# A change to a kernel

A Trainium2 kernel in Tile. Each change is traced through the code before it is run; then its result is given, and at the end why.

## The inputs

From the reference program:

~~~python
kernel_name = 'mk_macaron_d2_jaxref_r8_13ceb9'
~~~

The reference program's inputs, by name, type and shape:

~~~text
L0_attn_x: float32 [8, 256, 128]
L0_attn_w_qkv: float32 [384, 128]
L0_attn_b_qkv: float32 [384]
L0_attn_w_lepe: float32 [128, 1, 3]
L0_attn_b_lepe: float32 [128]
L0_ffn_router_w: float32 [64, 128]
L0_ffn_w_gate: float32 [64, 128, 96]
L0_ffn_w_up: float32 [64, 128, 96]
L0_ffn_w_down: float32 [64, 96, 128]
L0_ffn_ws_gate_up: float32 [128, 192]
L0_ffn_ws_down: float32 [96, 128]
L1_attn_Wq: float32 [128, 1024]
L1_attn_bq: float32 [1024]
L1_attn_Wk: float32 [128, 1024]
L1_attn_Wv: float32 [128, 1024]
L1_attn_Wproj: float32 [1024, 128]
L1_attn_bproj: float32 [128]
L1_attn_Wr: float32 [128, 160]
L1_attn_br: float32 [160]
L1_attn_b_nd: float32 [10, 128]
L1_ffn_Wg: float32 [128, 8]
L1_ffn_bg: float32 [8]
L1_ffn_W1: float32 [8, 128, 512]
L1_ffn_b1: float32 [8, 512]
L1_ffn_W2: float32 [8, 512, 128]
L1_ffn_b2: float32 [8, 128]
~~~

## The kernel

This version passes the check below. Parts that the changes do not touch are left out, as marked.

~~~python
# ... lines 1 to 3 stand in the diff
import concourse.bass as bass
import concourse.tile as tile
from concourse import mybir
from concourse._compat import with_exitstack
from concourse.masks import make_identity
F32 = mybir.dt.float32
I32 = mybir.dt.int32
AF = mybir.ActivationFunctionType
ALU = mybir.AluOpType
AX = mybir.AxisListType
PSUM = bass.MemoryType.PSUM
DRAM = bass.MemoryType.DRAM
P = 128
T = 2048
NT = T // P
C = 128
NB0 = 8
N0 = 256
H0 = 16
D0 = 8
E0 = 64
# ... lines 25 to 31 stand in the diff
MAXLEN = 128
NEG = -1000000000.0
E1 = 8
FF = 512
XR = C + 2 * E1
NBLK = 2 * T // P + E1 - 1
class Net:
    def __init__(self, ctx, tc, a, out):
        self.tc, self.nc, self.a, self.out = tc, tc.nc, a, out
        self.turn = 0
        nc = self.nc
        self.const = ctx.enter_context(tc.tile_pool(name="const", bufs=1))
        const = self.const
        self.X = const.tile([P, NT, C], F32, name="X")
# ... lines 46 to 48 left out
        self.I = const.tile([P, P], F32, name="I")
        make_identity(nc, self.I)
        self.eps = const.tile([P, 1], F32, name="eps")
        nc.vector.memset(self.eps, 1e-5)
    def evac(self, i, out, in_):
        if i % 2:
            self.nc.scalar.copy(out, in_)
        else:
            self.nc.vector.tensor_copy(out, in_)
    def layernorm(self, pool, psum, tag, xnT, keep=None):
        nc = self.nc
        st = pool.tile([P, NT, 6], F32, name="ln_st")
        mv = pool.tile([P, NT, 2], F32, name="ln_mv")
        for c in range(NT):
            nc.vector.bn_stats(st[:, c, :], self.X[:, c, :])
        for c in range(NT):
            nc.vector.bn_aggr(mv[:, c, :], st[:, c, :])
        rs = pool.tile([P, NT], F32, name="ln_rs")
        nc.scalar.activation(rs, mv[:, :, 1], AF.Sqrt, bias=self.eps)
        nc.vector.reciprocal(rs, rs)
        for q in range(4):
            ps = psum.tile([P, 512], F32, tag=tag, name="ln_ps")
            for k in range(4):
                c = 4 * q + k
                xn = keep(c) if keep is not None else pool.tile([P, C], F32, name="ln_xn", bufs=4)
                nc.vector.tensor_scalar(
                    xn, self.X[:, c, :], mv[:, c, 0:1], rs[:, c : c + 1], ALU.subtract, ALU.mult
                )
                nc.tensor.transpose(ps[:, k * P : (k + 1) * P], xn, self.I)
            self.evac(q, xnT[:, q * 512 : (q + 1) * 512], ps)
    def load_l0(self, pool):
        nc, a = self.nc, self.a
        w = {}
        w["router"] = pool.tile([P, E0], F32, name="w_router")
        nc.scalar.dma_start(w["router"], a["router_t"])
        w["sgu"] = pool.tile([P, 2 * F0], F32, name="w_sgu")
# ... lines 85 to 102 stand in the diff
        nc.scalar.dma_start(w["bqkv"], a["L0_attn_b_qkv"].partition_broadcast(P))
        w["bv"] = pool.tile([P, 1], F32, name="w_bv")
        nc.scalar.dma_start(w["bv"], a["L0_attn_b_qkv"][2 * C : 3 * C].unsqueeze(1))
        w["lepe"] = pool.tile([P, 3], F32, name="w_lepe")
        nc.scalar.dma_start(w["lepe"], a["L0_attn_w_lepe"].rearrange("c o k -> c (o k)"))
        w["blepe"] = pool.tile([P, 1], F32, name="w_blepe")
# ... lines 109 to 213 stand in the diff
                    out=G[:, k, :],
                    out_offset=None,
                    in_=rows[:, :],
# ... lines 217 to 256 stand in the diff
                    py[64 * u : 64 * u + 64, e // 2, :],
                    hT[:, e * CAP : (e + 1) * CAP],
                    w["down"][g][:, e, :],
# ... lines 260 to 300 stand in the diff
        psum = s.enter_context(tc.tile_pool(name="a0_ps", bufs=1, space=PSUM))
# ... lines 302 to 327 stand in the diff
            t = big.tile([P, 2, 2, H0, 32], F32, name=f"QK{i}")
            nc.gpsimd.memset(t, 0.0)
            nc.gpsimd.memset(t[:, :, 1, :, D0 : D0 + 1].squeeze(3), 1.0)
            QK.append(t)
        for i in range(NV):
            t = big.tile([P, 2, H0, 32], F32, name=f"V1{i}")
            nc.gpsimd.memset(t, 0.0)
            nc.gpsimd.memset(t[:, :, :, D0 : D0 + 1].squeeze(3), 1.0)
            V1.append(t)
        def heads_T(qk, which, name):
            dst = pool.tile([P, 4, N0], F32, name=name)
            for u in range(2):
                pt = bank("pth")
                for g in range(4):
                    nc.tensor.transpose(
                        pt[:, g * P : (g + 1) * P],
                        qk[:, u, which, 4 * g : 4 * g + 4, :].rearrange("p h i -> p (h i)"),
                        self.I,
                    )
                nc.scalar.copy(
                    dst[:, :, u * P : (u + 1) * P], pt.rearrange("p (g s) -> p g s", g=4)
                )
            return dst
        F, M, Rs, KTs, QTs, QMs, OTs, les = {}, {}, {}, {}, {}, {}, {}, {}
        def project(b):
# ... lines 353 to 362 stand in the diff
            nc.gpsimd.tensor_scalar(m, f[:, :, 0 : 2 * C], 0.0, None, ALU.min)
            nc.gpsimd.tensor_copy(
                v1[:, :, :, 0:D0], f[:, :, 2 * C :].rearrange("p u (h d) -> p u h d", d=D0)
            )
            F[b], M[b] = f, m
        def exponent(b):
            nc.scalar.activation(M[b], M[b], AF.Exp)
        def rotate(b):
            f, m = F.pop(b), M.pop(b)
            nc.vector.scalar_tensor_tensor(m, f[:, :, 0 : 2 * C], 0.0, m, ALU.max, ALU.add)
            mv = m.rearrange("p u (h i t) -> p u h i t", i=D0 // 2, t=2)
            sh = [P, 2, 2 * H0, D0 // 2]
            r = Rs[b] = [pool.tile(sh, F32, name=f"rope{i}", bufs=1) for i in range(4)]
            for u in range(2):
                one = sh[:1] + sh[2:]
                cos, sin = (w["rope"][:, k, u, :].unsqueeze(1).to_broadcast(one) for k in range(2))
                x1, x2 = mv[:, u, :, :, 0], mv[:, u, :, :, 1]
                for i, (x, y) in enumerate(((x1, cos), (x2, sin), (x1, sin), (x2, cos))):
                    nc.gpsimd.tensor_tensor(r[i][:, u], x, y, ALU.mult)
        def place(b):
            qk, r = QK[b % NQ], Rs.pop(b)
            nc.gpsimd.memset(qk[:, :, 0, :, D0 : D0 + 1].squeeze(3), 0.0)
            qv = qk.rearrange("p u w h i -> p u (w h) i")
            nc.vector.tensor_tensor(qv[:, :, :, 0 : D0 : 2], r[0], r[1], ALU.subtract)
            nc.vector.tensor_tensor(qv[:, :, :, 1 : D0 : 2], r[2], r[3], ALU.add)
# ... lines 388 to 394 stand in the diff
            nc.scalar.activation(vT[:, 1 : N0 + 1], pv[:, 0:N0], AF.Identity, bias=w["bv"])
            le = pool.tile([P, N0], F32, name="le")
            nc.gpsimd.tensor_scalar(
                le, vT[:, 1 : N0 + 1], w["lepe"][:, 1:2], w["blepe"], ALU.mult, ALU.add
# ... lines 399 to 406 left out
        def lepe_add(b):
            le, _ = les.pop(b)
            pl = psum.tile([P, 512], F32, tag="pt", name="pl")
# ... lines 410 to 445 left out
            pt = psum.tile([P, 512], F32, tag="pt", name="ptm")
# ... lines 447 to 471 left out
        def finish(b):
            OT = OTs.pop(b)
            for u in range(2):
                pt = psum.tile([P, H0, 32], F32, tag=("pt", "pa")[u], name="ptb")
# ... lines 476 to 483 left out
                at = pool.tile([P, C], F32, name="at")
# ... lines 485 to 490 left out
                xs = self.X[:, 2 * b + u, :]
                nc.gpsimd.tensor_tensor(xs, xs, at, ALU.add)
        def ready(b, i):
            if i == 0:
                exponent(b + 1)
            elif i == 1:
                rotate(b + 1)
            elif i == 3:
                place(b + 1)
            elif i == 5:
# ... lines 501 to 510 stand in the diff
        for n in range(END + LAG + 5):
            b, i = n // 8, n % 8
            first = (b, i) if n < END else None
            m = n - LAG
            second = (m // 8, m % 8) if 0 <= m < END else None
            out = products(first, second)
# ... lines 517 to 538 left out
            if first:
                if b + 1 < NB0:
                    ready(b, i)
                if i == 1:
                    lepe(b)
                elif i == 3:
# ... lines 545 to 552 stand in the diff
        w["g"] = pool.tile([P, E1], F32, name="w_g")
        nc.scalar.dma_start(w["g"], a["L1_ffn_Wg"])
# ... lines 555 to 560 left out
        for name, op in (("low", ALU.is_gt), ("upto", ALU.is_ge)):
            w[name] = pool.tile([P, E1, E1], F32, name=f"w_{name}")
            nc.gpsimd.memset(w[name], 1.0)
            nc.gpsimd.affine_select(
                out=w[name],
                in_=w[name],
                compare_op=op,
                fill=0.0,
                base=0,
# ... lines 570 to 572 left out
        w["ones"] = pool.tile([P, P], F32, name="w_ones")
# ... lines 574 to 603 left out
        for key, src in (("q", "L1_attn_Wq"), ("k", "L1_attn_Wk"), ("v", "L1_attn_Wv")):
# ... lines 605 to 621 left out
        for j in range(4):
            r = slice(32 * j, 32 * j + NR)
            nc.scalar.dma_start(w["bnd"][r, :], a["b_nd_r"])
            for g in range(4):
                at = (4 * (g % 2) + j) * NR
                nc.scalar.dma_start(
                    w["brp"][r, g : g + 1], a["br_t"][at : at + NR, g // 2 : g // 2 + 1]
                )
        self.w1 = w
    def l1_fill(self, dr):
# ... lines 632 to 658 stand in the diff
        for g in range(G):
            nc.vector.bn_stats(st[:, g, :], X[:, g, :])
        for g in range(G):
            nc.vector.bn_aggr(mv[:, g, :], st[:, g, :])
        rs = pool.tile([P, G], F32, name="rt_rs")
        nc.scalar.activation(rs, mv[:, :, 1], AF.Sqrt, bias=self.eps)
        yield
        nc.vector.reciprocal(rs, rs)
        pt = psum.tile([P, 512], F32, tag=ta, name="rt_t")
        for g in range(G):
            xn = XS[:, g, 0:C]
# ... lines 670 to 676 left out
        pl = psum.tile([P, G, E1], F32, tag=tb, name="rt_l")
        for g in range(G):
            nc.tensor.matmul(pl[:, g, :], xT[:, g * P : (g + 1) * P], w["g"], start=True, stop=True)
        pr = pool.tile(full, F32, name="rt_pr")
# ... lines 681 to 689 left out
        sh = [P, G, E1, E1]
# ... lines 691 to 693 left out
        own = pr.unsqueeze(3).to_broadcast(sh)
# ... lines 695 to 700 left out
        sel = pool.tile(full, F32, name="rt_sel")
        nc.vector.tensor_scalar(sel, rank, 1.5, None, ALU.is_lt)
        pf = psum.tile([P, G + 1, E1], F32, tag=tb, name="rt_f")
# ... lines 704 to 724 left out
        to = pool.tile(full, F32, name="rt_to")
# ... lines 726 to 739 left out
        at = pool.tile([P, G, 2], F32, name="rt_at")
# ... lines 741 to 764 left out
    def apart(self, inst, group):
        key = f"{group}{self.turn}"
        self.tc.declare_no_dep(inst.ins, group=key, reason="rows are distinct")
        self.tc.add_to_no_dep_group(key, inst.ins)
    def l1_experts(self, dr, out=None):
        with ExitStack() as s:
            self._l1_experts(s, dr, out)
    def _l1_experts(self, s, dr, out):
        nc, w = self.nc, self.w1
        big = s.enter_context(self.tc.tile_pool(name="e1_big", bufs=1))
        pool = s.enter_context(self.tc.tile_pool(name="e1", bufs=3))
        psum = s.enter_context(self.tc.tile_pool(name="e1_ps", bufs=2, space=PSUM))
        KF = FF // P
        n = self.taken
        nj = big.tile([P, E1, T // P], F32, name="nj")
        sh = [P, E1, T // P]
# ... lines 781 to 786 left out
        up = big.tile([P, E1, E1], F32, name="up")
        nc.vector.tensor_tensor(up, w["upto"], nb.unsqueeze(1).to_broadcast([P, E1, E1]), ALU.mult)
# ... lines 789 to 791 left out
        sh = [P, NBLK, E1]
# ... lines 793 to 803 left out
        first = big.tile([P, NBLK], F32, name="first")
# ... lines 805 to 820 left out
        nc.vector.tensor_scalar(bad, bad, w["own"], 1.0e6, ALU.is_le, ALU.mult)
        b1 = big.tile([P, NBLK, KF], F32, name="b1")
        bt = big.tile([P, NBLK, KF, E1], F32, name="bt")
        sh = [P, NBLK, KF, E1]
# ... lines 825 to 842 left out
        es, rs, ws = {}, {}, {}
# ... lines 844 to 848 left out
            xb = pool.tile([P, XR], F32, name="xb", bufs=4)
# ... lines 850 to 855 left out
        def turned(i, xb):
            pt = psum.tile([P, P], F32, tag="pt", name="e_t")
            nc.tensor.transpose(pt, xb[:, 0:C], self.I)
            xT = pool.tile([P, P], F32, name="e_xT")
            nc.scalar.copy(xT, pt)
            own = pool.tile([P, 2, E1], F32, name="e_own")
            nc.vector.tensor_tensor(
                own,
                xb[:, C:XR].rearrange("p (k e) -> p k e", k=2),
                is_[:, i, :].unsqueeze(1).to_broadcast([P, 2, E1]),
                ALU.mult,
            )
            wv = pool.tile([P, 2], F32, name="e_wv", bufs=6)
            nc.vector.tensor_reduce(wv, own, AX.X, ALU.add)
            to = pool.tile([P, 1], I32, name="e_to", bufs=6)
            nc.vector.tensor_tensor(to, wv[:, 1:2], bad[:, i : i + 1], ALU.add)
            return xT, wv, to
        def hidden(i, xT, w1):
            h = pool.tile([P, KF, P], F32, name="e_h")
            for half in range(2):
                ph = psum.tile([P, 2, P], F32, tag=f"ph{half}", name="e_ph")
                for kk in range(2):
                    k = 2 * half + kk
                    nc.tensor.matmul(
                        ph[:, kk, :], w1[:, k * P : (k + 1) * P], xT, start=True, stop=True
                    )
                for kk in range(2):
                    k = 2 * half + kk
                    bias = b1[:, i, k : k + 1]
                    if half:
                        nc.vector.tensor_scalar(h[:, k, :], ph[:, kk, :], bias, 0.0, ALU.add, ALU.max)
                    else:
                        nc.scalar.activation(h[:, k, :], ph[:, kk, :], AF.Relu, bias=bias)
            return h
# ... lines 890 to 893 left out
            py = psum.tile([P, C], F32, tag="py", name="e_py")
# ... lines 895 to 916 left out
        for i in range(NBLK + 1):
# ... lines 918 to 921 left out
            if i < NBLK:
                xT, wv, to = tr.pop(i)
# ... lines 924 to 926 left out
            last = (i, h, wv, to)
        ys = dr["y1"].rearrange("(c p k) d -> p c k d", p=P, k=2)
        for q in range(4):
            cs = slice(4 * q, 4 * q + 4)
            yb = big.tile([P, 4, 2, C], F32, name="yb", bufs=2)
            nc.sync.dma_start(yb, ys[:, cs])
            for k in range(2):
                nc.vector.tensor_tensor(self.X[:, cs, :], self.X[:, cs, :], yb[:, :, k, :], ALU.add)
# ... lines 935 to 946 stand in the diff
    def in_turn(groups):
        for n in range(len(groups) + 8):
            for i, g in enumerate(groups):
                if i <= n:
                    next(g, None)
    def l1_attn(self, dr):
        with ExitStack() as s:
            self._l1_attn(s, dr)
    def _l1_attn(self, s, dr):
        nc, tc, w = self.nc, self.tc, self.w1
        gdram = dr["bias"]
        big = s.enter_context(tc.tile_pool(name="a1_big", bufs=1))
        pool = s.enter_context(tc.tile_pool(name="a1", bufs=2))
        psum = s.enter_context(tc.tile_pool(name="a1_ps", bufs=2, space=PSUM))
        xnT = big.tile([P, T], F32, name="a1_xnT")
# ... lines 962 to 983 left out
            pg = [psum.tile([P, 2, 512], F32, tag="ps", name="pg") for _ in range(2)]
# ... lines 985 to 1049 left out
                ps = psum.tile([P, 2, 512], F32, tag="ps", name="ps_s")
# ... lines 1051 to 1063 left out
        def softmax(pss, EX):
            L = pool.tile([P, 4, 3 * P], F32, name="L")
            nm = pool.tile([P, 4, 2], F32, name="nm")
            sm = pool.tile([P, 4, 2], F32, name="sm")
# ... lines 1068 to 1096 left out
        def turned(i, L, PT):
            pt = psum.tile([P, 512], F32, tag="pt", name="pt1")
            for k in range(3):
                nc.tensor.transpose(
                    pt[:, k * P : (k + 1) * P], L[:, i, k * P : (k + 1) * P], self.I
                )
            self.evac(i, PT[:, i, :], pt[:, 0 : 3 * P])
# ... lines 1104 to 1160 left out
        for n in range(N + 1):
            b, q = n // NQ, n % NQ
            if n < N:
# ... lines 1164 to 1166 left out
                L = softmax(pss, EXs.pop(n))
                if n + 1 < N:
                    qk = queries(n + 1)
            if last is not None:
                PT = pool.tile([P, 4, 3 * P], F32, name="PT1")
# ... lines 1172 to 1196 left out
        for _ in range(8):
# ... lines 1198 to 1200 left out
def kernel_body(ctx: ExitStack, tc: tile.TileContext, a, out):
    nc = tc.nc
    net = Net(ctx, tc, a, out)
    dram = ctx.enter_context(tc.tile_pool(name="dram", bufs=1, space=DRAM))
    rows = dram.tile([T + 1, XW], F32, name="rows")
    dr = {
        "bias": [
            [dram.tile([H1 * P, 2 * P], F32, name=f"bias{k}{u}") for u in range(2)]
            for k in range(2)
        ],
# ... lines 1211 to 1229 stand in the diff
_INS = [
    "L0_attn_x", "L0_attn_b_qkv", "L0_attn_w_lepe", "L0_attn_b_lepe",
    "L0_ffn_w_gate", "L0_ffn_w_up", "L0_ffn_w_down", "L0_ffn_ws_gate_up", "L0_ffn_ws_down",
# ... lines 1233 to 1235 left out
def _rope_tables():
    div = np.exp(np.arange(0, D0, 2, dtype=np.float32) * np.float32(-np.log(10000.0) / D0))
    ang = np.arange(N0, dtype=np.float32)[:, None] * div.astype(np.float32)
# ... lines 1239 to 1265 left out
~~~

## The check

Each version is built for the chip and then run in the instruction-level simulator with its race detector on. The run must end, and the outputs must be finite and agree with the reference within bounds. A version can fail by a data race, a semaphore race, a deadlock, NaN or inf, wrong values, a read of memory that it has not written, or a refusal by the build. The simulator fills memory that was never written with NaN and refuses most reads of bytes that still belong to an earlier tile. Tile gives a tile its slot at its first write; tiles of one tag take their slots in the order in which the code first writes them, while other ready work may be reordered; a deadlock over slots is found when the kernel is built. The race detector takes semaphore waits and drains, with what follows from them, as order. Queue order serves between TensorE's matmuls and transposes, except in the row-tile case below; on another engine it does not order a compute instruction's write after an earlier compute instruction's read, whatever the distance. It also counts as data races, when nothing orders them, two engines on one PSUM bank and 32-partition quadrant, reads included; two matmuls from different row tiles of one tiling mode into one bank and quadrant; and two Pool instructions in which different Q7 cores both read or both write the same 16 partitions, the cores being counted from each operand's start partition. A wait on an engine's compute instruction covers its earlier compute instructions. Most reads of SBUF or PSUM bytes last written under another tensor's name are refused, padding included.

## Change 1, to the kernel above

~~~diff
--- before.py
+++ after.py
@@ -1,3 +1,4 @@
+import itertools
 import math
 from contextlib import ExitStack
 import numpy as np
@@ -25,7 +26,8 @@
 K0 = 8
 F0 = 96
 CAP = 64
-XW = C + E0
+LARGE = 12582912.0
+XW = C + 2 * E0
 H1 = 16
 DQ = 64
 NR = 10
@@ -85,18 +87,6 @@
         nc.scalar.dma_start(w["sgu"], a["L0_ffn_ws_gate_up"])
         w["sdown"] = pool.tile([F0, C], F32, name="w_sdown")
         nc.scalar.dma_start(w["sdown"], a["L0_ffn_ws_down"])
-        w["gate"], w["up"], w["down"] = [], [], []
-        for g in range(8):
-            es = slice(8 * g, 8 * g + 8)
-            for key, src, rows, cols in (
-                ("gate", "L0_ffn_w_gate", P, F0),
-                ("up", "L0_ffn_w_up", P, F0),
-                ("down", "L0_ffn_w_down", F0, C),
-            ):
-                t = pool.tile([rows, 8, cols], F32, name=f"w_{key}{g}")
-                eng = nc.scalar if key == "up" else nc.sync
-                eng.dma_start(t, a[src][es].rearrange("e d f -> d e f"))
-                w[key].append(t)
         w["qkv"] = pool.tile([P, 3 * C], F32, name="w_qkv")
         nc.scalar.dma_start(w["qkv"], a["qkv_t"])
         w["bqkv"] = pool.tile([P, 3 * C], F32, name="w_bqkv")
@@ -109,105 +99,80 @@
         nc.scalar.dma_start(w["blepe"], a["L0_attn_b_lepe"].unsqueeze(1))
         w["rope"] = pool.tile([P, 2, 2, D0 // 2], F32, name="w_rope")
         nc.scalar.dma_start(w["rope"], a["rope"])
-        w["iota"] = pool.tile([P, T], F32, name="w_iota")
-        nc.gpsimd.iota(
-            w["iota"], [[1, T]], base=0, channel_multiplier=0, allow_small_or_imprecise_dtypes=True
+        self.zero = self.const.tile([P, K0 * C], F32, name="zeros")
+        nc.gpsimd.memset(self.zero, 0.0)
+        for name, base, step in (("rev", T, -1), ("t8", -1, K0)):
+            w[name] = pool.tile([P, NT], F32, name=f"w_{name}")
+            nc.gpsimd.iota(
+                w[name],
+                [[P * step, NT]],
+                base=base,
+                channel_multiplier=step,
+                allow_small_or_imprecise_dtypes=True,
+            )
+        w["eighth"] = pool.tile([P, P], F32, name="w_eighth")
+        nc.gpsimd.memset(w["eighth"], 0.125)
+        w["notless"] = pool.tile([P, P], F32, name="w_notless")
+        nc.gpsimd.memset(w["notless"], -0.125)
+        nc.gpsimd.affine_select(
+            out=w["notless"],
+            in_=w["notless"],
+            compare_op=ALU.is_ge,
+            fill=0.0,
+            base=0,
+            pattern=[[-1, P]],
+            channel_multiplier=1,
         )
-        w["rev"] = pool.tile([P, NT], F32, name="w_rev")
-        nc.gpsimd.iota(
-            w["rev"], [[-P, NT]], base=T, channel_multiplier=-1, allow_small_or_imprecise_dtypes=True
+        w["go"] = pool.tile([P, 4, E0], F32, name="w_go")
+        nc.gpsimd.memset(w["go"], 1.0)
+        nc.gpsimd.memset(w["go"][:, :, 0:1], 0.0)
+        w["same"] = pool.tile([P, 16], F32, name="w_same")
+        nc.vector.tensor_reduce(
+            w["same"], self.I.rearrange("p (b e) -> p e b", b=8), AX.X, ALU.add
         )
+        w["put"] = pool.tile([P, 184], F32, name="w_put")
+        nc.gpsimd.memset(w["put"], 0.0)
+        for u in range(2):
+            nc.vector.tensor_reduce(
+                w["put"][:, 56 + 64 * u : 64 + 64 * u], self.I.rearrange("p (b e) -> p b e", b=8), AX.X, ALU.add
+            )
         self.w0 = w
-    def l0_ffn(self, rows):
+    def load_experts(self, pool):
+        nc, a, w = self.nc, self.a, self.w0
+        w["gate"], w["up"], w["down"] = [], [], []
+        for g in range(8):
+            es = slice(8 * g, 8 * g + 8)
+            for key, src, rows, cols in (
+                ("gate", "L0_ffn_w_gate", P, F0),
+                ("up", "L0_ffn_w_up", P, F0),
+                ("down", "L0_ffn_w_down", F0, C),
+            ):
+                t = pool.tile([rows, 8, cols], F32, name=f"w_{key}{g}")
+                nc.sync.dma_start(t, a[src][es].rearrange("e d f -> d e f"))
+                w[key].append(t)
+    def clear(self, y):
+        yv = y.rearrange("(c p k) d -> p c (k d)", p=P, k=K0)
+        for c in range(0, NT, 2):
+            self.nc.sync.dma_start(
+                yv[:, c : c + 2], self.zero.unsqueeze(1).to_broadcast([P, 2, K0 * C])
+            )
+            yield
+    def l0_ffn(self, rows, y8):
         with ExitStack() as s:
-            self._l0_ffn(s, rows)
-    def _l0_ffn(self, s, rows):
+            self._l0_ffn(s, rows, y8)
+        self.turn += 1
+    def _l0_ffn(self, s, rows, y8):
         nc, tc, w = self.nc, self.tc, self.w0
         big = s.enter_context(tc.tile_pool(name="f0_big", bufs=1))
+        psum = s.enter_context(tc.tile_pool(name="f0_ps", bufs=1, space=PSUM))
+        xnT = big.tile([P, T], F32, name="f0_xnT")
+        toki = big.tile([P, E0 // 2], I32, name="toki")
+        with ExitStack() as s2:
+            self.l0_lists(s2, psum, xnT, toki, rows)
+        psy = s.enter_context(tc.tile_pool(name="f0_psy", bufs=4, space=PSUM))
         pool = s.enter_context(tc.tile_pool(name="f0", bufs=2))
-        psum = s.enter_context(tc.tile_pool(name="f0_ps", bufs=1, space=PSUM))
-        xg = big.tile([P, NT, XW], F32, name="xg")
-        xnT = big.tile([P, T], F32, name="f0_xnT")
-        self.layernorm(pool, psum, "pt", xnT, keep=lambda c: xg[:, c, 0:C])
-        out_rows = rows[0:T, :].rearrange("(c p) k -> p c k", p=P)
-        nc.sync.dma_start(out_rows[:, :, 0:C], xg[:, :, 0:C])
-        pr = big.tile([P, NT, E0], F32, name="pr")
-        for h, tag in ((0, "pg"), (1, "pu")):
-            cs = slice(8 * h, 8 * h + 8)
-            pl = psum.tile([P, 8, E0], F32, tag=tag, name="pl")
-            for k in range(8):
-                c = 8 * h + k
-                nc.tensor.matmul(
-                    pl[:, k, :], xnT[:, c * P : (c + 1) * P], w["router"], start=True, stop=True
-                )
-            mx = pool.tile([P, 8], F32, name="mx")
-            nc.vector.tensor_reduce(mx, pl, AX.X, ALU.max)
-            nc.vector.tensor_tensor(
-                pr[:, cs, :], pl, mx.unsqueeze(2).to_broadcast([P, 8, E0]), ALU.subtract
-            )
-            nc.scalar.activation(pr[:, cs, :], pr[:, cs, :], AF.Exp)
-            sm = pool.tile([P, 8], F32, name="sm")
-            nc.vector.tensor_reduce(sm, pr[:, cs, :], AX.X, ALU.add)
-            nc.vector.reciprocal(sm, sm)
-            nc.vector.tensor_tensor(
-                pr[:, cs, :], pr[:, cs, :], sm.unsqueeze(2).to_broadcast([P, 8, E0]), ALU.mult
-            )
-        top = big.tile([P, NT, 8], F32, name="top")
-        rest = big.tile([P, NT, E0], F32, name="rest")
-        for c in range(NT):
-            nc.vector.max(top[:, c, :], pr[:, c, :])
-            nc.vector.match_replace(rest[:, c, :], top[:, c, :], pr[:, c, :], -1.0)
-        nc.vector.tensor_scalar(rest, rest, 0.0, None, ALU.is_lt)
-        keys = big.tile([P, NT, E0], F32, name="keys")
-        nc.vector.tensor_tensor(
-            keys, rest, w["rev"].unsqueeze(2).to_broadcast([P, NT, E0]), ALU.mult
-        )
-        s8 = pool.tile([P, NT], F32, name="s8")
-        nc.vector.tensor_reduce(s8, top, AX.X, ALU.add)
-        nc.vector.reciprocal(s8, s8)
-        nc.vector.tensor_tensor(rest, rest, pr, ALU.mult)
-        nc.vector.tensor_tensor(
-            xg[:, :, C:XW], rest, s8.unsqueeze(2).to_broadcast([P, NT, E0]), ALU.mult
-        )
-        nc.sync.dma_start(out_rows[:, :, C:XW], xg[:, :, C:XW])
-        keyT = big.tile([E0, T], F32, name="keyT")
-        for q in range(4):
-            pk = psum.tile([P, 512], F32, tag="py" if q % 2 else "pt", name="pk")
-            for k in range(4):
-                nc.tensor.transpose(pk[0:E0, k * P : (k + 1) * P], keys[:, 4 * q + k, :], self.I)
-            self.evac(q, keyT[:, q * 512 : (q + 1) * 512], pk[0:E0, :])
-        first = big.tile([E0, 2, CAP], F32, name="first")
-        for r in range(CAP // 8):
-            best = first[:, 0, 8 * r : 8 * r + 8]
-            nc.vector.max(best, keyT)
-            if r < CAP // 8 - 1:
-                nc.vector.match_replace(keyT, best, keyT, 0.0)
-        nc.vector.tensor_copy(first[:, 1, :], first[:, 0, :])
-        pf = psum.tile([P, 512], F32, tag="pt", name="pf")
-        nc.tensor.transpose(
-            pf[:, 0:E0], first.rearrange("e u c -> e (u c)"), self.I[0:E0, 0:E0]
-        )
-        tok = big.tile([P, E0 // 2], F32, name="tok")
-        pfv = pf[:, 0:E0].rearrange("p (j u) -> p u j", u=2)
-        for u in range(2):
-            r = slice(64 * u, 64 * u + 64)
-            nc.vector.tensor_scalar(tok[r, :], pfv[r, u, :], -1.0, float(T), ALU.mult, ALU.add)
-        toki = big.tile([P, E0 // 2], I32, name="toki")
-        nc.vector.tensor_copy(toki, tok)
-        acc = psum.tile([P, 4, 512], F32, name="acc")
-        for tb in range(4):
-            ts = slice(tb * 512, (tb + 1) * 512)
-            pg = psum.tile([P, 512], F32, tag="pg", name="spg")
-            pu = psum.tile([P, 512], F32, tag="pu", name="spu")
-            nc.tensor.matmul(pg[0:F0, :], w["sgu"][:, 0:F0], xnT[:, ts], start=True, stop=True)
-            nc.tensor.matmul(pu[0:F0, :], w["sgu"][:, F0:], xnT[:, ts], start=True, stop=True)
-            sg = pool.tile([F0, 512], F32, name="sg")
-            nc.scalar.activation(sg, pg[0:F0, :], AF.Silu)
-            hT = pool.tile([F0, 512], F32, name="hT")
-            nc.vector.tensor_tensor(hT, sg, pu[0:F0, :], ALU.mult)
-            nc.tensor.matmul(acc[:, tb, :], w["sdown"], hT, start=True, stop=False)
         def gathered(g):
-            G = pool.tile([P, 4, XW], F32, name="G", bufs=3)
+            G = pool.tile([P, 4, XW], F32, name="G", bufs=4)
             for k in range(4):
                 j = 4 * g + k
                 nc.gpsimd.indirect_dma_start(
@@ -217,40 +182,37 @@
                     in_offset=bass.IndirectOffsetOnAxis(ap=toki[:, j : j + 1], axis=0),
                 )
             return G
-        def selects(g):
-            S = []
-            for k in range(4):
-                t = pool.tile([P, T], F32, name="S", bufs=4)
-                j = 4 * g + k
-                eng = nc.gpsimd if k == 3 else nc.vector
-                eng.tensor_scalar(t, w["iota"], tok[:, j : j + 1], None, ALU.is_equal)
-                S.append(t)
-            return S
-        def experts(g, G):
-            pt = psum.tile([P, 512], F32, tag="pt", name="ptx")
+        def turned(g, G):
+            pt = psum.tile([P, 512], F32, tag="pt", name="ptx", bufs=2)
             for k in range(4):
                 nc.tensor.transpose(pt[:, k * P : (k + 1) * P], G[:, k, 0:C], self.I)
             xb = pool.tile([P, 512], F32, name="xb")
             nc.scalar.copy(xb, pt)
             Gf = G.rearrange("p k x -> p (k x)")
-            wc = pool.tile([P, 4], F32, name="wc")
+            wc = pool.tile([P, 4], F32, name="wc", bufs=4)
+            to = pool.tile([P, 4], I32, name="to", bufs=4)
             for u in range(2):
                 r = slice(64 * u, 64 * u + 64)
-                at = C + 8 * g + u
-                nc.vector.tensor_copy(wc[r, :], Gf[r, at : at + 3 * (XW + 2) + 1 : XW + 2])
+                for k, t in enumerate((wc, to)):
+                    at = C + k * E0 + 8 * g + u
+                    nc.vector.tensor_copy(t[r, :], Gf[r, at : at + 3 * (XW + 2) + 1 : XW + 2])
+            return xb, wc, to
+        def hidden(g, xb):
             pg = psum.tile([P, 512], F32, tag="pg", name="epg")
             pu = psum.tile([P, 512], F32, tag="pu", name="epu")
-            for e in range(8):
-                cs = slice(e * CAP, (e + 1) * CAP)
-                nc.tensor.matmul(pg[0:F0, cs], w["gate"][g][:, e, :], xb[:, cs], start=True, stop=True)
-            for e in range(8):
-                cs = slice(e * CAP, (e + 1) * CAP)
-                nc.tensor.matmul(pu[0:F0, cs], w["up"][g][:, e, :], xb[:, cs], start=True, stop=True)
+            for ps, key in ((pg, "gate"), (pu, "up")):
+                for e in range(8):
+                    cs = slice(e * CAP, (e + 1) * CAP)
+                    nc.tensor.matmul(ps[0:F0, cs], w[key][g][:, e, :], xb[:, cs], start=True, stop=True)
+            return gated(pg, pu)
+        def gated(pg, pu):
             sg = pool.tile([F0, 512], F32, name="sg")
             nc.scalar.activation(sg, pg[0:F0, :], AF.Silu)
             hT = pool.tile([F0, 512], F32, name="hT")
             nc.vector.tensor_tensor(hT, sg, pu[0:F0, :], ALU.mult)
-            py = psum.tile([P, 4, C], F32, tag="py", name="py")
+            return hT
+        def results(g, hT, wc, to):
+            py = psy.tile([P, 4, C], F32, tag="py", name="py")
             for e in range(8):
                 u = e % 2
                 nc.tensor.matmul(
@@ -260,41 +222,195 @@
                     start=True,
                     stop=True,
                 )
-            y = pool.tile([P, 4, C], F32, name="y")
+            y = pool.tile([P, 4, C], F32, name="y", bufs=3)
             nc.vector.tensor_tensor(y, py, wc.unsqueeze(2).to_broadcast([P, 4, C]), ALU.mult)
-            return y
-        def combine(g, y, S):
             for k in range(4):
-                for tb in range(4):
+                i = nc.gpsimd.indirect_dma_start(
+                    out=y8[:, :],
+                    out_offset=bass.IndirectOffsetOnAxis(ap=to[:, k : k + 1], axis=0),
+                    in_=y[:, k, :],
+                    in_offset=None,
+                    bounds_check=K0 * T - 1,
+                    oob_is_err=False,
+                )
+                self.apart(i, "y8")
+        def shared(q):
+            ts = slice(q * 512, (q + 1) * 512)
+            pg = psum.tile([P, 512], F32, tag="pg", name="spg")
+            pu = psum.tile([P, 512], F32, tag="pu", name="spu")
+            nc.tensor.matmul(pg[0:F0, :], w["sgu"][:, 0:F0], xnT[:, ts], start=True, stop=True)
+            nc.tensor.matmul(pu[0:F0, :], w["sgu"][:, F0:], xnT[:, ts], start=True, stop=True)
+            hT = gated(pg, pu)
+            yield
+            ps = psy.tile([P, 4, C], F32, tag="py", name="psh")
+            for k in range(4):
+                nc.tensor.matmul(
+                    ps[:, k, :], hT[:, k * P : (k + 1) * P], w["sdown"], start=True, stop=True
+                )
+            xs = self.X[:, 4 * q : 4 * q + 4, :]
+            nc.vector.scalar_tensor_tensor(xs, ps, 0.5, xs, ALU.mult, ALU.add)
+        GA = 4
+        Gs = {g: gathered(g) for g in range(GA)}
+        turn, hid = {}, {}
+        aside = None
+        for n in range(8 + 2):
+            if n < 8:
+                turn[n] = turned(n, Gs.pop(n))
+            if aside is not None:
+                next(aside, None)
+            if 0 <= n - 1 < 8:
+                hid[n - 1] = hidden(n - 1, turn[n - 1][0])
+            if n % 2 == 0 and n < 8:
+                aside = shared(n // 2)
+                next(aside)
+            if n >= 2:
+                _, wc, to = turn.pop(n - 2)
+                results(n - 2, hid.pop(n - 2), wc, to)
+            if n + GA < 8:
+                Gs[n + GA] = gathered(n + GA)
+    def l0_lists(self, s, psum, xnT, toki, rows):
+        nc, tc, w = self.nc, self.tc, self.w0
+        big = s.enter_context(tc.tile_pool(name="l0_big", bufs=1))
+        pool = s.enter_context(tc.tile_pool(name="l0", bufs=2))
+        out_rows = rows[0:T, :].rearrange("(c p) k -> p c k", p=P)
+        st = big.tile([P, NT, 6], F32, name="st")
+        mv = big.tile([P, NT, 2], F32, name="mv")
+        for c in range(NT):
+            nc.vector.bn_stats(st[:, c, :], self.X[:, c, :])
+        for c in range(NT):
+            nc.vector.bn_aggr(mv[:, c, :], st[:, c, :])
+        rs = big.tile([P, NT], F32, name="rs")
+        nc.scalar.activation(rs, mv[:, :, 1], AF.Sqrt, bias=self.eps)
+        nc.vector.reciprocal(rs, rs)
+        upto = big.tile([P, NT, E0], F32, name="upto")
+        psf = s.enter_context(tc.tile_pool(name="l0_ps", bufs=1, space=PSUM))
+        found = psf.tile([P, 4, 512], F32, name="found")
+        def quarter(q):
+            cs = slice(4 * q, 4 * q + 4)
+            full = [P, 4, E0]
+            xg = pool.tile([P, 4, XW], F32, name="xg", bufs=3)
+            pt = psum.tile([P, 512], F32, tag="pt", name="pt", bufs=2)
+            for k in range(4):
+                c = 4 * q + k
+                nc.vector.tensor_scalar(
+                    xg[:, k, 0:C], self.X[:, c, :], mv[:, c, 0:1], rs[:, c : c + 1],
+                    ALU.subtract, ALU.mult,
+                )
+                nc.tensor.transpose(pt[:, k * P : (k + 1) * P], xg[:, k, 0:C], self.I)
+            xs = xnT[:, q * 512 : (q + 1) * 512]
+            nc.scalar.copy(xs, pt)
+            yield
+            pl = psum.tile(full, F32, tag="pg", name="pl")
+            for k in range(4):
+                nc.tensor.matmul(
+                    pl[:, k, :], xs[:, k * P : (k + 1) * P], w["router"], start=True, stop=True
+                )
+            mx = pool.tile([P, 4], F32, name="mx")
+            nc.vector.tensor_reduce(mx, pl, AX.X, ALU.max)
+            pr = pool.tile(full, F32, name="pr", bufs=3)
+            nc.vector.tensor_tensor(pr, pl, mx.unsqueeze(2).to_broadcast(full), ALU.subtract)
+            nc.scalar.activation(pr, pr, AF.Exp)
+            yield
+            top = pool.tile([P, 4, 8], F32, name="top")
+            rest = pool.tile(full, F32, name="rest")
+            for k in range(4):
+                nc.vector.max(top[:, k, :], pr[:, k, :])
+                nc.vector.match_replace(rest[:, k, :], top[:, k, :], pr[:, k, :], -1.0)
+            sel = pool.tile(full, F32, name="sel", bufs=3)
+            nc.vector.tensor_scalar(sel, rest, 0.0, None, ALU.is_lt)
+            for k in range(4):
+                c = 4 * q + k
+                if c:
+                    nc.gpsimd.tensor_tensor(upto[:, c, :], upto[:, c - 1, :], sel[:, k, :], ALU.add)
+                else:
+                    nc.gpsimd.tensor_copy(upto[:, c, :], sel[:, k, :])
+            s8 = pool.tile([P, 4], F32, name="s8")
+            nc.vector.tensor_reduce(s8, top, AX.X, ALU.add)
+            nc.vector.tensor_scalar(s8, s8, 2.0, None, ALU.mult)
+            nc.vector.reciprocal(s8, s8)
+            nc.vector.tensor_tensor(rest, sel, pr, ALU.mult)
+            nc.vector.tensor_tensor(
+                xg[:, :, C : C + E0], rest, s8.unsqueeze(2).to_broadcast(full), ALU.mult
+            )
+            nth = pool.tile(full, F32, name="nth")
+            nc.vector.tensor_tensor_scan(
+                nth.rearrange("p c e -> p (c e)"),
+                w["go"].rearrange("p c e -> p (c e)"),
+                sel.rearrange("p c e -> p (c e)"),
+                0.0,
+                ALU.mult,
+                ALU.add,
+            )
+            nc.gpsimd.tensor_tensor(
+                xg[:, :, C + E0 : XW], nth, w["t8"][:, cs].unsqueeze(2).to_broadcast(full), ALU.add
+            )
+            nc.gpsimd.dma_start(out_rows[:, cs, :], xg)
+            yield
+            pp = psum.tile(full, F32, tag="pu", name="pp")
+            nc.tensor.matmul(pp, w["notless"], sel, start=True, stop=False)
+            nc.tensor.matmul(pp, w["eighth"], upto[:, cs, :], start=False, stop=True)
+            at = pool.tile(full, F32, name="at")
+            nc.vector.scalar_tensor_tensor(at, sel, -125.0, pp, ALU.mult, ALU.add)
+            ab = pool.tile([P, 2] + full[1:], F32, name="ab")
+            nc.vector.tensor_scalar(ab[:, 0], at, -0.4375, LARGE, ALU.add, ALU.add)
+            nc.vector.scalar_tensor_tensor(
+                ab[:, 1], ab[:, 0], -LARGE, at, ALU.add, ALU.subtract
+            )
+            A = pool.tile([P, 16, 8, 16], F32, name="A")
+            B = pool.tile([P, 8] + full[1:], F32, name="B")
+            key = w["rev"][:, cs].unsqueeze(2).to_broadcast(full)
+            for i in range(8):
+                nc.vector.scalar_tensor_tensor(
+                    B[:, i], ab[:, 0], LARGE - 125.0 + i, key, ALU.is_equal, ALU.mult
+                )
+            for i in range(8):
+                nc.vector.tensor_scalar(
+                    A[:, :, i, :],
+                    ab[:, 1].rearrange("p c (g e) -> p (c g) e", e=16),
+                    -0.125 * i,
+                    None,
+                    ALU.is_equal,
+                )
+            yield
+            for k in range(4):
+                c = 4 * q + k
+                for g in range(4):
+                    es = slice(16 * g, 16 * g + 16)
                     nc.tensor.matmul(
-                        acc[:, tb, :],
-                        y[:, k, :],
-                        S[k][:, tb * 512 : (tb + 1) * 512],
-                        start=False,
-                        stop=(g == 7 and k == 3),
+                        found[:, g, 0:P],
+                        A[:, 4 * k + g].rearrange("p b e -> p (b e)"),
+                        B[:, :, k, es],
+                        start=(c == 0),
+                        stop=(c == NT - 1),
                     )
-        Gs = {g: gathered(g) for g in range(2)}
-        y_last = None
-        for g in range(8):
-            if g + 2 < 8:
-                Gs[g + 2] = gathered(g + 2)
-            y = experts(g, Gs.pop(g))
-            if y_last is not None:
-                combine(g - 1, *y_last)
-            y_last = (y, selects(g))
-        combine(7, *y_last)
-        for tb in range(4):
-            ot = pool.tile([P, 512], F32, name="ot")
-            nc.scalar.mul(ot, acc[:, tb, :], 0.5)
-            pt = psum.tile([P, 4, C], F32, tag=("pt", "py", "pg", "pu")[tb], name="pto")
-            for k in range(4):
-                nc.tensor.transpose(pt[:, k, :], ot[:, k * P : (k + 1) * P], self.I)
-            xs = self.X[:, 4 * tb : 4 * tb + 4, :]
-            nc.vector.tensor_tensor(xs, xs, pt, ALU.add)
-    def l0_attn(self):
+        self.in_turn([quarter(q) for q in range(4)])
+        own = big.tile([P, 4, 8, 16], F32, name="own")
+        sh = [P, 4, 8, 16]
+        nc.vector.tensor_tensor(
+            own,
+            found[:, :, 0:P].rearrange("p g (a e) -> p g a e", e=16),
+            w["same"].unsqueeze(1).unsqueeze(1).to_broadcast(sh),
+            ALU.mult,
+        )
+        pf = psum.tile([P, 512], F32, tag="pt", name="pf", bufs=2)
+        for a in range(8):
+            nc.tensor.matmul(
+                pf[:, 0:E0],
+                w["put"][:, 56 - 8 * a : 184 - 8 * a],
+                own[:, :, a, :],
+                start=(a == 0),
+                stop=(a == 7),
+            )
+        tok = big.tile([P, E0 // 2], F32, name="tok")
+        pfv = pf[:, 0:E0].rearrange("p (j u) -> p u j", u=2)
+        for u in range(2):
+            r = slice(64 * u, 64 * u + 64)
+            nc.vector.tensor_scalar(tok[r, :], pfv[r, u, :], -1.0, float(T), ALU.mult, ALU.add)
+        nc.vector.tensor_copy(toki, tok)
+    def l0_attn(self, y8, fills):
         with ExitStack() as s:
-            self._l0_attn(s)
-    def _l0_attn(self, s):
+            self._l0_attn(s, y8, fills)
+    def _l0_attn(self, s, y8, fills):
         nc, tc, w = self.nc, self.tc, self.w0
         big = s.enter_context(tc.tile_pool(name="a0_big", bufs=1))
         pool = s.enter_context(tc.tile_pool(name="a0", bufs=2))
@@ -302,26 +418,46 @@
         scale = 1.0 / math.sqrt(D0)
         def bank(name):
             return psum.tile([P, 512], F32, tag="ps", name=name, bufs=6)
-        xnT = big.tile([P, T], F32, name="a0_xnT")
-        st = pool.tile([P, NT, 6], F32, name="ln_st")
-        mv = pool.tile([P, NT, 2], F32, name="ln_mv")
-        for c in range(NT):
-            nc.vector.bn_stats(st[:, c, :], self.X[:, c, :])
-        for c in range(NT):
-            nc.vector.bn_aggr(mv[:, c, :], st[:, c, :])
-        rs = pool.tile([P, NT], F32, name="ln_rs")
-        nc.scalar.activation(rs, mv[:, :, 1], AF.Sqrt, bias=self.eps)
-        nc.vector.reciprocal(rs, rs)
-        for q in range(4):
-            ps = bank("ln_ps")
-            for k in range(4):
-                c = 4 * q + k
-                xn = pool.tile([P, C], F32, name="ln_xn", bufs=4)
+        y8v = y8.rearrange("(c p k) d -> p c (k d)", p=P, k=K0)
+        ys, lns, xns, xnT = {}, {}, {}, {}
+        def load(c):
+            ys[c] = pool.tile([P, K0 * C], F32, name="y8b")
+            nc.sync.dma_start(ys[c], y8v[:, c])
+        def add(c):
+            t = pool.tile([P, C], F32, name="ysum")
+            y = ys.pop(c).rearrange("p (k d) -> p d k", k=K0)
+            nc.vector.tensor_reduce(t, y, AX.X, ALU.add)
+            xs = self.X[:, c, :]
+            nc.gpsimd.tensor_tensor(xs, xs, t, ALU.add)
+        def norm(b):
+            st = pool.tile([P, 2, 6], F32, name="ln_st")
+            mv = pool.tile([P, 2, 2], F32, name="ln_mv")
+            xs = self.X[:, 2 * b : 2 * b + 2, :]
+            for u in range(2):
+                nc.vector.bn_stats(st[:, u, :], xs[:, u, :])
+            for u in range(2):
+                nc.vector.bn_aggr(mv[:, u, :], st[:, u, :])
+            rs = pool.tile([P, 2], F32, name="ln_rs")
+            nc.scalar.activation(rs, mv[:, :, 1], AF.Sqrt, bias=self.eps)
+            lns[b] = mv, rs
+        def normed(b):
+            mv, rs = lns.pop(b)
+            nc.vector.reciprocal(rs, rs)
+            xs = self.X[:, 2 * b : 2 * b + 2, :]
+            xn = pool.tile([P, 2, C], F32, name="ln_xn")
+            for u in range(2):
                 nc.vector.tensor_scalar(
-                    xn, self.X[:, c, :], mv[:, c, 0:1], rs[:, c : c + 1], ALU.subtract, ALU.mult
-                )
-                nc.tensor.transpose(ps[:, k * P : (k + 1) * P], xn, self.I)
-            nc.scalar.copy(xnT[:, q * 512 : (q + 1) * 512], ps)
+                    xn[:, u, :], xs[:, u, :], mv[:, u, 0:1], rs[:, u : u + 1],
+                    ALU.subtract, ALU.mult,
+                )
+            xns[b] = xn
+        def normed_T(b):
+            xn = xns.pop(b)
+            ps = psum.tile([P, 512], F32, tag="pt", name="ln_ps")
+            for u in range(2):
+                nc.tensor.transpose(ps[:, u * P : (u + 1) * P], xn[:, u, :], self.I)
+            xnT[b] = pool.tile([P, N0], F32, name="a0_xnT", bufs=3)
+            nc.scalar.copy(xnT[b], ps[:, 0:N0])
         NQ, NV = 2, 3
         QK, V1 = [], []
         for i in range(NQ):
@@ -353,10 +489,9 @@
             v1 = V1[b % NV]
             f = pool.tile([P, 2, 3 * C], F32, name="qkv", bufs=1)
             for u in range(2):
-                c = 2 * b + u
                 pq = bank("pq")
                 nc.tensor.matmul(
-                    pq[:, 0 : 3 * C], xnT[:, c * P : (c + 1) * P], w["qkv"], start=True, stop=True
+                    pq[:, 0 : 3 * C], xnT[b][:, u * P : (u + 1) * P], w["qkv"], start=True, stop=True
                 )
                 nc.vector.tensor_tensor(f[:, u, :], pq[:, 0 : 3 * C], w["bqkv"], ALU.add)
             m = pool.tile([P, 2, 2 * C], F32, name="elu", bufs=1)
@@ -388,7 +523,7 @@
         def lepe(b):
             pv = psum.tile([P, 512], F32, tag="pt", name="pv")
             nc.tensor.matmul(
-                pv[:, 0:N0], w["qkv"][:, 2 * C :], xnT[:, b * N0 : (b + 1) * N0], start=True, stop=True
+                pv[:, 0:N0], w["qkv"][:, 2 * C :], xnT.pop(b), start=True, stop=True
             )
             vT = pool.tile([P, N0 + 2], F32, name="vT")
             nc.gpsimd.memset(vT[:, 0 : N0 + 2 : N0 + 1], 0.0)
@@ -501,10 +636,21 @@
                 KTs[b + 1] = heads_T(QK[(b + 1) % NQ], 1, "KT")
             elif i == 6:
                 QTs[b + 1] = heads_T(QK[(b + 1) % NQ], 0, "QT")
-        project(0)
-        for i in range(7):
+        for c in range(2):
+            load(c)
+        for b in range(2):
+            for c in range(2 * b, 2 * b + 2):
+                add(c)
+                load(c + 2)
+            norm(b)
+            normed(b)
+            normed_T(b)
+            project(b)
+            if b == 0:
+                for i in range(4):
+                    ready(-1, i)
+        for i in range(4, 7):
             ready(-1, i)
-        project(1)
         LAG = 4
         END = 8 * NB0
         PTs = {}
@@ -545,8 +691,22 @@
                     lepe_sum(b)
                 elif i == 5:
                     lepe_add(b)
-                elif i == 6 and b + 2 < NB0:
-                    project(b + 2)
+                if b + 2 < NB0:
+                    if i < 2:
+                        c = 2 * b + 4 + i
+                        add(c)
+                        if c + 2 < NT:
+                            load(c + 2)
+                    elif i == 2:
+                        norm(b + 2)
+                    elif i == 3:
+                        normed(b + 2)
+                    elif i == 4:
+                        normed_T(b + 2)
+                    elif i == 6:
+                        project(b + 2)
+                if n % 2 == 0:
+                    next(fills, None)
     def load_l1(self, pool):
         nc, a = self.nc, self.a
         w = {}
@@ -632,27 +792,36 @@
         nc = self.nc
         neg = self.const.tile([P, P], F32, name="neg")
         nc.gpsimd.memset(neg, NEG)
-        zero = self.const.tile([P, XR], F32, name="zeros")
-        nc.gpsimd.memset(zero, 0.0)
         for row in dr["bias"]:
             for t in row:
                 nc.sync.dma_start(
                     bass.AP(t.tensor, t.offset, [[2 * P, P], [2 * P * P, H1], [1, P]]),
                     neg.unsqueeze(1).to_broadcast([P, H1, P]),
                 )
+                yield
         for e in range(E1):
             nc.sync.dma_start(
                 dr["x1"][e * T : (e + 1) * T].rearrange("(k p) x -> p k x", p=P),
-                zero.unsqueeze(1).to_broadcast([P, T // P, XR]),
-            )
+                self.zero[:, 0:XR].unsqueeze(1).to_broadcast([P, T // P, XR]),
+            )
+            yield
     def l1_begin(self, pool):
         self.taken = pool.tile([P, E1], F32, name="taken", bufs=2)
         self.nc.vector.memset(self.taken, 0.0)
-    def l1_route(self, cs, pool, psum, ta, tb, dr):
+    def l1_route(self, cs, pool, psum, ta, tb, dr, y8=None):
         nc, tc, w = self.nc, self.tc, self.w1
         G, c0 = len(cs), cs[0]
         full = [P, G, E1]
         X = self.X[:, c0 : c0 + G, :]
+        if y8 is not None:
+            y = pool.tile([P, G, K0, C], F32, name="y8g", bufs=2)
+            nc.sync.dma_start(
+                y, y8.rearrange("(c p k) d -> p c k d", p=P, k=K0)[:, c0 : c0 + G]
+            )
+            ps = psum.tile([P, G, C], F32, tag=ta, name="y8s")
+            for k in range(K0):
+                nc.tensor.matmul(ps, self.I, y[:, :, k, :], start=(k == 0), stop=(k == K0 - 1))
+            nc.vector.tensor_tensor(X, X, ps, ALU.add)
         XS = pool.tile([P, G, XR], F32, name="XS")
         st = pool.tile([P, G, 6], F32, name="rt_st")
         mv = pool.tile([P, G, 2], F32, name="rt_mv")
@@ -935,12 +1104,13 @@
             if out is not None:
                 nc.scalar.dma_start(out[:, cs, :], self.X[:, cs, :])
         self.turn += 1
-    def l1_ffn_route(self, dr):
+    def l1_ffn_route(self, dr, y8):
         with ExitStack() as s:
             pool = s.enter_context(self.tc.tile_pool(name="r1", bufs=4))
             psum = s.enter_context(self.tc.tile_pool(name="r1_ps", bufs=4, space=PSUM))
             groups = [
-                self.l1_route(range(4 * q, 4 * q + 4), pool, psum, "a", "b", dr) for q in range(4)
+                self.l1_route(range(4 * q, 4 * q + 4), pool, psum, "a", "b", dr, y8)
+                for q in range(4)
             ]
             self.in_turn(groups)
     @staticmethod
@@ -1211,19 +1381,24 @@
         "x1": dram.tile([E1 * T, XR], F32, name="x1"),
         "y1": dram.tile([2 * T, C], F32, name="y1"),
     }
+    y8 = [dram.tile([K0 * T, C], F32, name=f"y8{k}") for k in range(2)]
     with ExitStack() as s:
-        net.load_l0(s.enter_context(tc.tile_pool(name="w0", bufs=1)))
-        zero = net.const.tile([1, XW], F32, name="zero")
-        nc.vector.memset(zero, 0.0)
-        nc.scalar.dma_start(rows[T : T + 1, :], zero)
-        net.l0_ffn(rows)
-        net.l1_fill(dr)
-        net.l0_attn()
-        net.l0_ffn(rows)
+        pool = s.enter_context(tc.tile_pool(name="w0", bufs=1))
+        net.load_l0(pool)
+        none = net.const.tile([1, XW], F32, name="none")
+        nc.vector.memset(none, 0.0)
+        nc.vector.memset(none[:, C + E0 :], 1.0e6)
+        nc.scalar.dma_start(rows[T : T + 1, :], none)
+        for _ in net.clear(y8[0]):
+            pass
+        net.load_experts(pool)
+        net.l0_ffn(rows, y8[0])
+        net.l0_attn(y8[0], itertools.chain(net.clear(y8[1]), net.l1_fill(dr)))
+        net.l0_ffn(rows, y8[1])
     with ExitStack() as s:
         net.load_l1(s.enter_context(tc.tile_pool(name="w1", bufs=1)))
         net.l1_begin(net.const)
-        net.l1_ffn_route(dr)
+        net.l1_ffn_route(dr, y8[1])
         net.l1_experts(dr)
         net.l1_attn(dr)
         net.l1_experts(dr, out.rearrange("b (u p) c -> p (b u) c", p=P))
~~~

### Trace

**Step 1. Hunks in order.**
- `itertools`, `LARGE = 12582912.0`, and `XW = C + 2 * E0`, which is 256.
- `load_l0`: the expert weights move to `load_experts`. `w["iota"]` goes. New are `zeros`, `t8`, `eighth`, `notless`, `go`, `same` and `put`.
- `clear` writes zeros to `y8` by DMA.
- `_l0_ffn` scatters expert rows to `y8` instead of accumulating one-hot matmuls. Its PSUM tags are `pt`(2), `pg`, `pu` and `py`(4).
- `l0_lists` builds the expert lists by counting, in a 4-bank tile `found`.
- `_l0_attn`: each chunk of `y8` is loaded, added to X and normed per block. `xnT` becomes a dict with 3 slots. `fills` is advanced in the loop.
- `l1_fill` becomes a generator. `l1_route` sums `y8[1]` into X through PSUM. `kernel_body` is rewired.

**Step 2. Constants.** `notless[p, j]` keeps -0.125 where p - j >= 0, else 0. `rev` is T - 128c - p. `t8` is 8(128c + p) - 1. `same[p, e]` is 1 where p % 16 == e. `put[p, 56 + 64u + b]` is 1 where p // 16 == b; its `memset` over 184 columns comes first under the same name. Nothing is left unwritten.

**Step 3. Does the rank come out right?** The first matmul into `pp` gives -1/8 of the selected tokens p >= j in tile c. The second gives +1/8 of all selected through tile c, since `upto` sums tiles per partition. So `pp` is rank/8, exclusive.
`at` is rank/8 - 125 for a selected token and rank/8 otherwise.
For rank 0: -125.4375 + 12582912 = 12582786.5625, which rounds to 12582787, the constant `LARGE - 125.0 + 0`. For rank 7: -124.5625 gives 12582787.4375, again 12582787. Rank 8 gives -124.4375, hence 12582788.
`ab[:, 1]` is floor - at, exactly -i/8. All constants lie below 2^24, so they are exact in fp32. Unselected tokens have floor >= 0 and match no B. Ranks of 64 and above give -117 or more and match none. Capacity is respected.

**Step 4. `found` and `pf`.** `A[:, 4k+g]` has columns (b, e). `B[:, :, k, es]` has (a, e'), 128 columns. Each g has its own 2 KiB bank, so the four open groups do not clear one another. The Trainium skill's PSUM page makes a start clear only its own bank and quadrants.
`start=(c == 0)` must come first: `in_turn` brings q0 to its last segment at n=4, and q1, q2 and q3 at 5, 6 and 7. Closed by the order in `in_turn`.
`own` keeps e == e'. For a=0, columns 56:184 of `put` send b to row 64u + b; for a=7, 0:128 sends it to 64u + 56 + b. Row 64u + rank, column expert: the layout `pfv` expects. An empty slot gives key 0, so tok = 2048, the `none` row.

**Step 5. Slots in `l0_lists`.** `xg` has 3: at n=2, q0, q1 and q2 hold one each. q0's last use is the DMA in its third segment, at n=2, before q3 writes at n=3. `sel` and `pr` span two segments with 3 slots. A and B have 2, and the older group's last segment precedes the next group's fourth. PSUM: pt 2 + pg 1 + pu 1 + found 4 = 8. After `s2` closes, `psy` takes 4. It fits.

**Step 6. Weights and destinations.** `pr` is unnormalised, but dividing by twice the sum of the top eight cancels that and supplies the half. `go` zeroes the scan at e=0 of every chunk, so `nth` runs 1..8 over the selected. `nth + t8` gives 8t..8t+7, distinct. The -1 possible at token 0 belongs to an unselected expert and is never gathered for it.
`turned`: the last index is 192+56+1+774 = 1023, inside 1024. The stride of 258 moves one chunk and two experts. An empty slot gives 1e6, beyond `bounds_check=K0 * T - 1`, with `oob_is_err=False`. `none` gets both memsets before its DMA.

**Step 7. Slots in the expert loop: a deadlock on `hT`?** The default is 2. Order: s0, h0, h1, s1. At n=2, h0 and h1 are live while `next(aside)` wants s1, and `results(0)` comes later in code. So s1 waits for h0.
What does `results(0)` need? h0, `wc`, `to` and a `py` slot. In `py` the order is psh0, py0, psh1, so py0 does not wait on s1. On TensorE, `spg` and `spu` precede it but need only pg and pu, which h1's gating has freed. The matmuls of `results(0)` run, h0 is released, and s1 is written. At n=4, h2, h3 and s2 repeat this. A stall, no cycle.
G has 4 slots, and `gathered(n + GA)` follows `turned(n)`. `xb` has two live. `wc` and `to` have three live of 4. Shared blocks finish at n=1, 3, 5 and 7.

**Step 8. `y8` ordering.** The scatters are exempt from order only against their own group, keyed by `turn`, which rises after each `l0_ffn`. Their rows are distinct by step 6. Clears and readers are outside the group, so tracked dependencies remain. Dropped pairs leave rows that `clear` zeroed. `y8[1]` is cleared through `fills`: 8 + 4 + 8 = 20 items against 32 even trips of n below 64, so all are issued. `x1` and `bias` fills are covered too.

**Step 9. Attention.** Loads 0 and 1, then add 0, load 2, and so on; two `y8b` slots, each freed by the preceding add. Block b=0 of the loop adds 4 and 5; b=5 adds 14 and 15 and loads nothing. `norm(b + 2)` at i=2 follows both adds; `normed_T` at 4 precedes `project` at 6. `xnT.pop(b)` at i=1 comes after `project(b)`, with at most three live. `project(1)` reuses the single `qkv` and `elu` slots after `rotate(0)`. `ln_ps` takes the single `pt` bank and is copied out at once; how `ptm` is held lies in omitted lines.

**Step 10. `l1_route`.** `y8s` is one bank, 512 columns, eight accumulating matmuls with the identity, start only at k=0. Tag `a` has 4 slots, each drained before the same group's `rt_t`. `y8g` takes 32 KiB after `w0` is closed. X is updated before `bn_stats`.

**Step 11. Operand legality.** Vector operations have at most one PSUM input (`pp`, `ps`, `pl`, `found`, `pf`, `py` or `pu` in the list and expert code). Pool touches SBUF only. The 2-D output against a 3-D moving operand has equal counts, 128 and 64; the Trainium skill does not say how the builder compares shapes. Space in attention grows about 3 KiB in its pools and 4 KiB in const, while `w0` loses about 5 KiB.

**Step 12. Weighing.** No traced place fails. The riskiest new access is the unordered scatter to `y8`; the distinct 8t + nth - 1 rows, made by the scan over `go`, close it. What remains is the tight `hT` slots, the hidden `pt` use and the matmul shapes. The forecast is a pass.

Verdict before the run: it passes the check (chance of passing: 80 in 100).

### Result

The version passed the check. It also gave the right result on a Trainium2 chip.

## Why change 1 passed

A near version was refused by the build:

~~~text
ValueError: I-331: Engine Pool is invalid for TensorScalarPtr instruction. Must be DVE. A scalar_tensor_tensor runs only on the Vector engine (DVE), and the compiler refuses the program. Use nc.vector.scalar_tensor_tensor
  line 170, in _l0_ffn: self.l0_lists(s2, psum, xnT, toki, rows)
  line 383, in l0_lists: self.in_turn([quarter(q) for q in range(4)])
  line 1110, in in_turn: next(g, None)
  line 360, in quarter: eng.scalar_tensor_tensor(t, at, 8.0 * i - 1000.0, key, ALU.is_equal, ALU.mult)
~~~

From that version to this one (the hunks that bear on the fault; 11 others are left out):

~~~diff
--- before.py
+++ after.py
@@ -346,22 +349,24 @@
             pp = psum.tile(full, F32, tag="pu", name="pp")
             nc.tensor.matmul(pp, w["notless"], sel, start=True, stop=False)
-            nc.tensor.matmul(pp, w["ones"], upto[:, cs, :], start=False, stop=True)
+            nc.tensor.matmul(pp, w["eighth"], upto[:, cs, :], start=False, stop=True)
             at = pool.tile(full, F32, name="at")
-            nc.vector.scalar_tensor_tensor(at, sel, -1000.0, pp, ALU.mult, ALU.add)
-            ones = pool.tile(full, F32, name="ones")
-            nc.vector.tensor_scalar(ones, at, 1000.0, 8.0, ALU.add, ALU.mod)
-            nc.vector.tensor_tensor(at, at, ones, ALU.subtract)
+            nc.vector.scalar_tensor_tensor(at, sel, -125.0, pp, ALU.mult, ALU.add)
+            ab = pool.tile([P, 2] + full[1:], F32, name="ab")
+            nc.vector.tensor_scalar(ab[:, 0], at, -0.4375, LARGE, ALU.add, ALU.add)
+            nc.vector.scalar_tensor_tensor(
+                ab[:, 1], ab[:, 0], -LARGE, at, ALU.add, ALU.subtract
+            )
             A = pool.tile([P, 16, 8, 16], F32, name="A")
-            B = pool.tile([P, 6] + full[1:], F32, name="B")
-            B2 = pool.tile([P, 2] + full[1:], F32, name="B2")
+            B = pool.tile([P, 8] + full[1:], F32, name="B")
             key = w["rev"][:, cs].unsqueeze(2).to_broadcast(full)
             for i in range(8):
-                eng, t = (nc.vector, B[:, i]) if i < 6 else (nc.gpsimd, B2[:, i - 6])
-                eng.scalar_tensor_tensor(t, at, 8.0 * i - 1000.0, key, ALU.is_equal, ALU.mult)
+                nc.vector.scalar_tensor_tensor(
+                    B[:, i], ab[:, 0], LARGE - 125.0 + i, key, ALU.is_equal, ALU.mult
+                )
             for i in range(8):
                 nc.vector.tensor_scalar(
                     A[:, :, i, :],
-                    ones.rearrange("p c (g e) -> p (c g) e", e=16),
-                    float(i),
+                    ab[:, 1].rearrange("p c (g e) -> p (c g) e", e=16),
+                    -0.125 * i,
                     None,
                     ALU.is_equal,
~~~

The build rule comes from the message: "A scalar_tensor_tensor runs only on the Vector engine (DVE)". The near version chose `eng` as `nc.gpsimd` for `i` of 6 and 7 and called `eng.scalar_tensor_tensor(t, at, 8.0 * i - 1000.0, key, ALU.is_equal, ALU.mult)`; the message names that call. The passing version issues all eight on `nc.vector`, into one `B` of eight rows, so no Pool call of that kind is left in the new list code.

The values hold because the rank is kept in eighths. `at` is rank/8 - 125 for a selected token. Adding -0.4375 and then `LARGE` leaves a sum between 2^23 and 2^24, where fp32 steps by 1, so ranks 0 to 7 all become 12582787, which is `LARGE - 125.0 + i` at `i` = 0. Rank 8 gives 12582788. `ab[:, 1]` is then exactly minus the remainder in eighths, which `-0.125 * i` tests. The near version was refused before any run, so its `ALU.mod` arithmetic is not run.

The scatters stay distinct: `nth` plus `t8` gives rows 8t to 8t+7 for token t. Simulator and chip both gave the right result.

The trace in hindsight. Steps 3 and 4 decided the values: 12582786.5625 and 12582787.4375 both round to 12582787, and rank 64 gives -117, past the eight compared values. Step 11 looked at PSUM inputs and Pool's memory but did not ask which engine may run `scalar_tensor_tensor`, the point on which the near version was refused. Step 7 rightly placed the wait on `hT` that needs later code at even trips only; at n=3 the matmuls that read s1 come before h2 in the code, so a slot is freed without `results(1)`. The result settles the open doubts for this build: the `hT` slots, the 2-D output against a 3-D moving operand, and the `pt` use in left-out lines that step 9 named.

To carry over. When elementwise work is split between Vector and Pool, check each instruction by name for the engines the build allows: here `scalar_tensor_tensor` is Vector only.
